# A change to a kernel

A Trainium2 kernel in raw Bass. Each change is traced through the code before it is run; then its result is given, and at the end why.

## The inputs

From the reference program:

~~~python
kernel_name = 'mk_seq_preln_d1_jaxref_r8_15c86d'
~~~

The reference program's inputs, by name, type and shape:

~~~text
L0_attn_x: float32 [32, 256, 128]
L0_attn_W_hg: float32 [384, 128]
L0_attn_b_hg: float32 [384]
L0_attn_W_out: float32 [128, 192]
L0_attn_b_out: float32 [128]
L0_attn_h0: float32 [192]
L0_ffn_ln1_g: float32 [128]
L0_ffn_ln1_b: float32 [128]
L0_ffn_ln2_g: float32 [128]
L0_ffn_ln2_b: float32 [128]
L0_ffn_Wq: float32 [128, 128]
L0_ffn_Wk: float32 [128, 128]
L0_ffn_Wv: float32 [128, 128]
L0_ffn_Wo: float32 [128, 128]
L0_ffn_Wg: float32 [128, 8]
L0_ffn_W1: float32 [8, 128, 512]
L0_ffn_b1: float32 [8, 512]
L0_ffn_W2: float32 [8, 512, 128]
L0_ffn_b2: float32 [8, 128]
~~~

## The kernel

This version passes the check below. Parts that the changes do not touch are left out, as marked.

~~~python
from contextlib import ExitStack
import numpy as np
import concourse.bass as bass
from concourse import mybir
ALU = mybir.AluOpType
ACT = mybir.ActivationFunctionType
AX = mybir.AxisListType
F32 = mybir.dt.float32
F16 = mybir.dt.float16
I32 = mybir.dt.int32
U32 = mybir.dt.uint32
P = 128
D = 128
NB, SL = 32, 256
T = NB * SL
NT = T // P
NG = NT // 4
DI = 192
HC = DI // 2
H, DH = 16, 8
NE, F = 8, 512
FC = F // P
BS = 256
HB, HN, HG = NB // 2, NT // 2, NG // 2
HBLK = -(-(T // BS + NE - 1) // 4) * 4
NBLK = 2 * HBLK
EPS = 1e-5
MUL = 32.0
BIG = 3.0e38
C_ID = 0
C_MASK = C_ID + P
C_TRI = C_MASK + 5
C_KEY = C_TRI + P
C_END = C_KEY + NE
def constants():
# ... lines 36 to 53 left out
    c[:, C_KEY:C_KEY + NE] = NE - np.arange(NE)
    blocks = np.arange(NBLK, dtype=np.float32)[None]
    return c, sel.reshape(P, -1), blocks
def layer_kernel(nc, x, w_hg, b_hg, w_out, b_out, h0, g1, be1, g2, be2, wq, wk, wv, wo, wg, w1, b1,
                 w2, b2, const, const_sel, const_blk, out):
    x_tok = x.rearrange("b (m p) d -> p (b m) d", p=P)
    out_tok = out.rearrange("b (m p) d -> p (b m) d", p=P)
    xs = nc.dram_tensor("expert_in", (NBLK * BS, D), F32, kind="Internal").ap()
    ys = nc.dram_tensor("expert_out", (NBLK * BS, D), F32, kind="Internal").ap()
    ctx = ExitStack()
    with ctx:
        def sb(name, shape, dt=F32):
            return ctx.enter_context(nc.sbuf_tensor(name, shape, dt))
        def sem(name):
            return ctx.enter_context(nc.semaphore(name))
        bank = [ctx.enter_context(nc.psum_tensor(f"bank{k}", [P, 512], F32)) for k in range(8)]
        cst = sb("cst", [P, C_END])
        ident = cst[:, C_ID:C_ID + P]
        mask = [cst[:, C_MASK + j:C_MASK + j + 1] for j in range(5)]
        sel = sb("sel", [P, 5, 4, P], F16)
        blkn = sb("blkn", [1, NBLK])
        ones = sb("ones", [P, P])
        X = sb("X", [P, NT, D])
        HT = sb("HT", [P, T])
        MH = HT[:, :].rearrange("p (n d) -> p n d", d=D)
        Z = sb("Z", [P, NT, D])
        zflat = Z[:, :, :].rearrange("p n d -> p (n d)")
        mom = sb("mom", [P, 4, 6])
        ssum, sdif, sm2, sq = (sb(n, [P, 4]) for n in ("ssum", "sdif", "sm2", "sq"))
        mean, var, vare, rstd, var2, r12 = ([sb(f"{n}{s}", [P, 4]) for s in range(2)] for n in
                                            ("mean", "var", "vare", "rstd", "var2", "r12"))
        epsc = sb("epsc", [P, 4])
        mhalf = sb("mhalf", [P, 4])
        xh = [sb(f"xh{s}", [P, 4, D]) for s in range(2)]
        whg = sb("whg", [P, 4, HC])
        bhg = sb("bhg", [HC, 4])
        nbg = sb("nbg", [HC, 2])
        wout = sb("wout", [HC + 1, 2, D])
        h0s = sb("h0s", [HC, 2])
        h0g = sb("h0g", [HC, 2])
        h0t = sb("h0t", [HC, 2])
        aff = sb("aff", [P, 4])
        wqk = sb("wqk", [P, 2, D])
        wvo = sb("wvo", [P, 2, D])
# ... lines 98 to 102 left out
        KM = [sb(f"KM{s}", [P, 4, 4, SL], F16) for s in range(2)]
        VA = [sb(f"VA{s}", [P, 2, H, 32]) for s in range(2)]
        arena = sb("arena", [P, 6976])
        at = [0]
        def view(n, dt=F32):
            words = n if dt == F32 else n // 2
            v = arena[:, at[0]:at[0] + words]
            at[0] += words
            assert at[0] <= 6976
            return v if dt == F32 else v.bitcast(dt)
        def flat4(buf):
            return buf[:, :, :].rearrange("p a d -> p (a d)")
        def gate_view(k, s):
            return zflat[0:HC, (2 * k + s) * 1024:(2 * k + s + 1) * 1024].rearrange("p (u t) -> p u t", u=2)
# ... lines 117 to 120 left out
        htb = [view(SL) for _ in range(2)]
        two = flat4(xh[1]).bitcast(F16)
        hi = [view(512, F16), two[:, 0:512]]
        lo = [view(512, F16), two[:, 512:1024]]
        KA = view(1024, F16).rearrange("p (g t) -> p g t", g=4)
        QA = [v.rearrange("p (g t) -> p g t", g=4) for v in (view(1024, F16), flat4(xh[0]).bitcast(F16))]
        QM = [view(1024, F16).rearrange("p (g t) -> p g t", g=4) for _ in range(2)]
        nmax = view(2 * H).rearrange("p (t h) -> p t h", t=2)
        nmt = [view(SL, F16) for _ in range(2)]
        PT = [view(512) for _ in range(4)]
        CT = view(1024).rearrange("p (g t) -> p g t", g=4)
        rden = view(2 * H).rearrange("p (t h) -> p t h", t=2)
        CN = view(2 * D).rearrange("p (t d) -> p t d", t=2)
        CNT = view(SL)
        at[0] = 0
        MT = [view(512) for _ in range(2)]
        at[0] = 1024
        lg, key, oh1, oh2, l2, ohs, cum, dst, prd = (view(HN * NE) for _ in range(9))
        m1, m2, r1, r2, w_1, w_2, dif, d1f, d2f = (view(HN) for _ in range(9))
        tot, off, nblk, endb, cnti = (view(NE) for _ in range(5))
# ... lines 141 to 147 left out
        XB = [view(2 * D).rearrange("p (h d) -> p h d", h=2) for _ in range(4)]
        xm = view(BS)
        xmh = [view(BS, F16) for _ in range(2)]
        xml = [view(BS, F16) for _ in range(2)]
        G32 = [view(FC * BS) for _ in range(2)]
        GH = [view(FC * BS, F16) for _ in range(2)]
        GL = [view(FC * BS, F16) for _ in range(2)]
        YB = [view(2 * D).rearrange("p (h d) -> p h d", h=2) for _ in range(2)]
        at[0] = 0
        gat = [view(2 * D).rearrange("p (k d) -> p k d", k=2) for _ in range(8)]
        gat1 = Z[:, :, :].rearrange("p (n k) d -> p n k d", k=2)
        ob = [view(4 * D).rearrange("p (n d) -> p n d", n=4) for _ in range(2)]
        cmb = view(D)
        params_in = sem("params_in")
        bias_ready = sem("bias_ready")
        x_in = [sem(f"x_in{k}") for k in range(2)]
        dve_own = sem("dve_own")
        pool_own = sem("pool_own")
        zero_ready = sem("zero_ready")
        rows_clear = sem("rows_clear")
        ones_ready = sem("ones_ready")
        row_ones = sem("row_ones")
        preset = sem("preset")
        norm1 = sem("norm1")
        rs1 = sem("rs1")
        xh1 = sem("xh1")
        tp1 = sem("tp1")
        xt_ready = sem("xt_ready")
        hg_done = sem("hg_done")
        act_gates = sem("act_gates")
        relu_done = sem("relu_done")
        g_ready = sem("g_ready")
        v_ready = sem("v_ready")
        scan_done = sem("scan_done")
        y_done = sem("y_done")
        x1_ready = sem("x1_ready")
        norm3 = sem("norm3")
        rs3 = sem("rs3")
        xh3 = sem("xh3")
        z_ready = sem("z_ready")
        tp3 = sem("tp3")
        ht_ready = sem("ht_ready")
        htb_ready = sem("htb_ready")
        qk_done = sem("qk_done")
        v_done = sem("v_done")
        hi_ready = sem("hi_ready")
        lo_ready = sem("lo_ready")
        va_ready = sem("va_ready")
        selk_done = sem("selk_done")
        ka_ready = sem("ka_ready")
        km_ready = sem("km_ready")
        selq_done = sem("selq_done")
# ... lines 200 to 218 left out
        norm5 = sem("norm5")
        rs5 = sem("rs5")
        xh5 = sem("xh5")
        tp5 = sem("tp5")
        mt_ready = sem("mt_ready")
        mh_ready = sem("mh_ready")
        base_ready = sem("base_ready")
        lg_done = sem("lg_done")
# ... lines 227 to 240 left out
        gl_ready = sem("gl_ready")
        down_done = sem("down_done")
        yb_ready = sem("yb_ready")
        yb_out = [sem(f"yb_out{k}") for k in range(2)]
        gat_in = [sem(f"gat_in{k}") for k in range(8)]
        gat1_in = sem("gat1_in")
        comb = sem("comb")
        o_out = [sem(f"o_out{k}") for k in range(2)]
        den_ready = sem("den_ready")
        xm_own = sem("xm_own")
        gh_own = sem("gh_own")
        cmb_own = sem("cmb_own")
        NPAR = 19
        def flat(ap):
            return ap.rearrange("p a d -> p (a d)")
        def tile(buf, n):
            return flat(buf[:, bass.ds(n, 1), :])
        def tiles(buf, i):
            return buf[:, bass.ds(4 * i, 4), :]
        def cols(buf, i, n):
            return buf[:, bass.ds(i * n, n)]
        def used(eng, sem_, n):
            if not isinstance(n, int) or n >= 1:
                eng.wait_ge(sem_, n)
        def two_by_two(eng, n, body, lo=0):
            for i in range(2 * (lo == 0)):
                body(i, i)
            with eng.Fori(max(lo // 2, 1), n // 2) as r:
                for s in range(2):
                    body(2 * r + s, s)
        def peeled(eng, n, body):
            body(1, 1)
            body(2, 0)
            with eng.Fori(1, (n - 2) // 2) as r:
                for s in range(2):
                    body(2 * r + 1 + s, 1 - s)
        def sequences(eng, first, body):
            last = first + HB - 1
            body(first, 0, tail=False)
            body(first + 1, 1)
            with eng.Fori(first // 2 + 1, first // 2 + HB // 2 - 1) as r:
                for s in range(2):
                    body(2 * r + s, s)
            body(last - 1, 0, front=False)
            body(last, 1, front=False, nxt=False)
        def skewed(eng, n, first, second, lo=0):
            first(lo, 0)
            for i in range(2 * (lo == 0)):
                first(i + 1, 1 - i)
                second(i, i)
            with eng.Fori(max(lo // 2, 1), (n - 2) // 2) as r:
                for s in range(2):
                    first(2 * r + s + 1, 1 - s)
                    second(2 * r + s, s)
            first(n - 1, 1)
            second(n - 2, 0)
            second(n - 1, 1)
        def blocks(eng, first, body, second_half=None):
            for b in range(first, 4):
                body(b, b % 4)
            cut = HBLK // 4 - 2
            for r0, r1 in ((1, cut), (cut, NBLK // 4 - 2)) if second_half else ((1, NBLK // 4 - 2),):
                if second_half and r0 == cut:
                    second_half()
                with eng.Fori(r0, r1) as r:
                    for q in range(4):
                        body(4 * r + q, q)
            for b in range(NBLK - 8, NBLK):
                body(b, b % 4)
        def exists(b):
            return not isinstance(b, int) or 0 <= b < NBLK
        block = ctx.enter_context(nc.Block())
        @block.sync
        def _(sp):
            def par(dst, src):
                sp.dma_start(dst, src).then_inc(params_in, 16)
            def load_x(i, s):
                sp.dma_start(tiles(X, i), x_tok[:, bass.ds(4 * i, 4), :]).then_inc(x_in[s], 16)
            load_x(0, 0)
            load_x(1, 1)
            par(cst[:, :], const)
            par(sel[:, :, :, :].rearrange("p a g c -> p (a g c)"), const_sel)
            par(blkn[:, :], const_blk)
            par(whg[:, :, :], w_hg.rearrange("d (k c) -> d k c", c=HC))
            par(bhg[:, :], b_hg)
            par(wout[0:HC, :, :], w_out.rearrange("(u c) d -> c u d", c=HC))
            par(wout[HC:HC + 1, 1, :], b_out)
            par(h0s[:, :], h0)
            par(aff[:, 0:1], g1)
            par(aff[:, 1:2], be1)
            par(aff[:, 2:3], g2)
            par(aff[:, 3:4], be2)
            par(wqk[:, 0, :], wq)
            par(wqk[:, 1, :], wk)
            par(wvo[:, 0, :], wv)
            par(wvo[:, 1, :], wo)
            par(wgs[:, :], wg)
            par(b1s[:, :], b1)
            par(b2s[:, :, :], b2.rearrange("(a e) d -> a e d", a=1).broadcast_to([P, NE, D]))
            with sp.Fori(1, NG // 2) as r:
                for s in range(2):
                    sp.wait_ge(x_in[s], 16 * r)
                    load_x(2 * r + s, s)
            sp.wait_ge(zero_ready, 1)
            rows = NBLK * BS // P
            xz = xs.rearrange("(p r) d -> p (r d)", r=rows)
            for k in range(rows * D // 512):
                sp.dma_start(xz[:, 512 * k:512 * k + 512], zero).then_inc(rows_clear, 16)
            for k in range(2 * NE):
                if k >= 2:
                    sp.wait_ge(wsplit, 2 * (k - 1))
                e = k % NE
                if k < NE:
                    sp.dma_start(wst[k % 2][:, :], w1[e]).then_inc(wst_in[k % 2], 16)
                else:
                    sp.dma_start(wst[k % 2][:, :].rearrange("p (c f) -> p c f", c=FC),
                                 w2[e].rearrange("(c f) d -> f c d", f=P)).then_inc(wst_in[k % 2], 16)
            def store_block(b, s):
                sp.wait_ge(yb_ready, b + 1)
                sp.dma_start(ys[bass.ds(b * BS, BS), :].rearrange("(h p) d -> p h d", p=P), YB[s])\
                  .then_inc(yb_out[s], 16)
            blocks(sp, 0, lambda b, q: store_block(b, q % 2))
            for i in range(NG):
                sp.wait_ge(comb, 4 * i + 4)
                sp.dma_start(out_tok[:, 4 * i:4 * i + 4, :], ob[i % 2]).then_inc(o_out[i % 2], 16)
            for s in range(2):
                sp.wait_ge(o_out[s], 16 * NG // 2)
        @block.gpsimd
        def _(pool):
# ... lines 370 to 378 left out
            pool.wait_ge(preset, 4)
            def rsqrt(i, s, ready, done):
                pool.wait_ge(ready, i + 1)
                nc.gpsimd.tensor_tensor(rstd[s][:, :], vare[s][:, :], mhalf[:, :], ALU.pow).then_inc(done, 1)
            two_by_two(pool, NG, lambda i, s: rsqrt(i, s, norm1, rs1))
            def values_step(i, s):
                for u in range(2):
                    pool.wait_ge(g_ready, 2 * i + u + 1)
                    nc.gpsimd.tensor_tensor(zg[s][:, u, :], zg[s][:, u, :], hv[s][:, u, :], ALU.mult)\
                        .then_inc(v_ready, 1)
            two_by_two(pool, NG, values_step)
            def rsqrt_twice(i, s):
                rsqrt(i, s, norm3, pool_own)
                k = 5 * i + 2
                pool.wait_ge(pool_own, k + 1)
                nc.gpsimd.tensor_tensor(var2[s][:, :], var[s][:, :], rstd[s][:, :], ALU.mult).then_inc(pool_own, 1)
                pool.wait_ge(pool_own, k + 2)
                nc.gpsimd.tensor_tensor(var2[s][:, :], var2[s][:, :], rstd[s][:, :], ALU.mult).then_inc(pool_own, 1)
                pool.wait_ge(pool_own, k + 3)
                nc.gpsimd.tensor_tensor(var2[s][:, :], var2[s][:, :], epsc[:, :], ALU.add).then_inc(pool_own, 1)
                pool.wait_ge(pool_own, k + 4)
                nc.gpsimd.tensor_tensor(r12[s][:, :], var2[s][:, :], mhalf[:, :], ALU.pow).then_inc(pool_own, 1)
                pool.wait_ge(pool_own, k + 5)
                nc.gpsimd.tensor_tensor(r12[s][:, :], r12[s][:, :], rstd[s][:, :], ALU.mult).then_inc(rs3, 1)
            two_by_two(pool, NG, rsqrt_twice)
            def slice_step(b, s):
                nc.gpsimd.tensor_copy(htb[s], cols(HT, b, SL)).then_inc(htb_ready, 1)
# ... lines 406 to 417 left out
            def next_slice(b, s):
                pool.wait_ge(v_done, b - 1)
                slice_step(b, s)
# ... lines 421 to 423 left out
            def norm5_step(i, s):
                rsqrt(i, s, norm5, rs5)
                nc.gpsimd.tensor_tensor(tiles(X, i), tiles(X, i), tiles(Z, i), ALU.add).then_inc(base_ready, 1)
            def scatter(n):
                for k in range(2):
                    pool.indirect_dma_start(xs, bass.IndirectOffsetOnAxis(idx[:, k, n:n + 1], 0),
                                            MH[:, n, :], None).then_inc(scattered[n // HN], 16)
            two_by_two(pool, HG, norm5_step)
            pool.wait_ge(lg_done, HG)
            next_slice(HB, 0)
            next_slice(HB + 1, 1)
            pool.wait_ge(mh_ready, HG)
            pool.wait_ge(idx_ready, 1)
            for n in range(HN):
# ... lines 438 to 441 left out
            two_by_two(pool, NG, norm5_step, lo=HG)
            pool.wait_ge(mh_ready, NG)
            pool.wait_ge(idx_ready, 2)
            for n in range(HN, NT):
                scatter(n)
            pool.wait_ge(base_ready, NG)
            for half in range(2):
                for s in range(2):
                    pool.wait_ge(yb_out[s], 8 * HBLK * (half + 1))
                for n in range(half * HN, half * HN + HN):
                    if n >= HN + 8:
                        pool.wait_ge(comb, n - 7)
                    for k in range(2):
                        to, done = (gat[n % 8], gat_in[n % 8]) if half else (gat1[:, n], gat1_in)
                        pool.indirect_dma_start(to[:, k, :], None, ys[0:HBLK * BS * (half + 1), :],
                                                bass.IndirectOffsetOnAxis(idx[:, k, n:n + 1], 0))\
                            .then_inc(done, 16)
        @block.scalar
        def _(act):
            def copy(dst, src):
                return nc.scalar.activation(dst, src, ACT.Copy)
            def evac1(i, s):
                act.wait_ge(tp1, i + 1)
                copy(cols(HT, i, 512), bank[6 + s][:, :]).then_inc(xt_ready, 1)
            two_by_two(act, NG, evac1)
            act.wait_ge(bias_ready, 1)
            nc.scalar.activation(h0g[:, :], h0s[:, :], ACT.Sigmoid).then_inc(act_gates, 1)
            def gates(i, s):
                used(act, scan_done, 4 * (i - 1))
                for u in range(2):
                    act.wait_ge(hg_done, 2 * i + u + 1)
                    H_, G_ = bank[2 * u][0:HC, :], bank[2 * u + 1][0:HC, :]
                    nc.scalar.activation(zg[s][:, u, :], G_, ACT.Sigmoid, bias=bhg[:, 2 + u:3 + u])
                    nc.scalar.activation(ag[s][:, u, :], G_, ACT.Sigmoid, bias=nbg[:, u:u + 1], scale=-1.0)
                    nc.scalar.activation(sh[s][:, u, :], H_, ACT.Sigmoid, bias=bhg[:, u:u + 1])\
                        .then_inc(act_gates, 1)
            gates(0, 0)
            peeled(act, NG, gates)
            gates(NG - 1, 1)
            def evac3(i, s):
                act.wait_ge(tp3, i + 1)
                nc.scalar.activation(cols(HT, i, 512), bank[6 + s][:, :], ACT.Identity,
                                     bias=aff[:, 1:2], scale=aff[:, 0:1]).then_inc(ht_ready, 1)
            two_by_two(act, NG, evac3)
            def front_hi(n, s):
                act.wait_ge(qk_done, n + 1)
                copy(hi[s], bank[7][:, :]).then_inc(hi_ready, 1)
            def front_ka(n):
                used(act, km_ready, n)
                for half in range(2):
                    act.wait_ge(selk_done, 2 * n + half + 1)
                    nc.scalar.activation(flat(KA[:, 2 * half:2 * half + 2, :]), bank[6 + half][:, :],
                                         ACT.Identity, bias=mask[4]).then_inc(ka_ready, 1)
            def front_qa(n, s):
                for half in range(2):
                    act.wait_ge(selq_done, 2 * n + half + 1)
                    copy(flat(QA[s][:, 2 * half:2 * half + 2, :]), bank[6 + half][:, :]).then_inc(qa_ready, 1)
            def front_qm(n, s, half):
                act.wait_ge(selm_done, 2 * n + half + 1)
                copy(flat(QM[s][:, 2 * half:2 * half + 2, :]), bank[7 - half][:, :]).then_inc(qm_ready, 1)
            def exp_step(b, c):
                act.wait_ge(st_done, 16 * b + c + 1)
                used(act, pv_done, 16 * b + c - 3)
                nc.scalar.activation(PT[c % 4], bank[2 + c % 2][:, :], ACT.Exp, scale=DH ** -0.5)\
                    .then_inc(exp_done, 1)
            def ctx_evac(b, pair):
                act.wait_ge(pv_done, 16 * b + 8 * pair + 8)
                used(act, ctt_done, 2 * b)
                copy(flat(CT[:, 2 * pair:2 * pair + 2, :]), bank[4 + pair][:, :]).then_inc(ct_ready, 1)
            def attention(b, s, front=True, nxt=True, tail=True):
                for c in range(16):
# ... lines 513 to 516 left out
                        front_qm(b, s, 1)
                    if front and c == 6:
                        front_hi(b + 2, s)
                    if front and c == 8:
                        front_ka(b + 2)
                    if front and c == 9:
                        front_qa(b + 2, s)
                    if c == 10:
                        ctx_evac(b, 0)
                    if nxt and c == 12:
                        front_qm(b + 1, 1 - s, 0)
            def evac5(i, s):
                act.wait_ge(tp5, i + 1)
                used(act, lg_done, i - 1)
                nc.scalar.activation(MT[s], bank[6 + s][:, :], ACT.Identity,
                                     bias=aff[:, 3:4], scale=aff[:, 2:3]).then_inc(mt_ready, 1)
            for half in range(2):
                first = half * HB
                if half:
                    act.wait_ge(route_done, 1)
                for s in range(2):
                    front_hi(first + s, s)
                    front_ka(first + s)
                    front_qa(first + s, s)
                    if s == 0:
# ... lines 542 to 549 left out
            def load_block(b, q):
                act.dma_start(XB[q], xs[bass.ds(b * BS, BS), :].rearrange("(h p) d -> p h d", p=P))\
                  .then_inc(xb_in[q], 16)
            def x_hi(b, q):
                s = q % 2
                act.wait_ge(tp7, b + 1)
                if exists(b + 4):
                    load_block(b + 4, q)
                used(act, up_done, b - 1)
                nc.scalar.activation(xmh[s], bank[s][:, 0:BS], ACT.Identity,
                                     bias=aff[:, 3:4], scale=aff[:, 2:3]).then_inc(xmh_ready, 1)
            def gelu(b, s):
                e = act.value_load(blke[0:1, bass.ds(b, 1)], min_val=0, max_val=NE - 1)
                act.wait_ge(up_done, b + 1)
                used(act, gl_ready, b - 1)
                for c in range(FC):
                    last = nc.scalar.activation(G32[s][:, BS * c:BS * c + BS],
                                                bank[2 + 2 * s + c // 2][:, BS * (c % 2):BS * (c % 2) + BS],
                                                ACT.Gelu_apprx_tanh, bias=b1s[:, bass.ds(e * FC + c, 1)])
                last.then_inc(gelu_done, 1)
            def experts(b, q):
                if exists(b + 3):
                    x_hi(b + 3, (q + 3) % 4)
                if exists(b + 2):
                    gelu(b + 2, q % 2)
            act.wait_ge(scattered[0], 32 * HN)
            for q in range(4):
                load_block(q, q)
            blocks(act, -3, experts, second_half=lambda: act.wait_ge(scattered[1], 32 * HN))
        @block.vector
        def _(dve):
            V = nc.vector
            count = [0]
            for s in range(2):
                V.memset(ot[s][HC:HC + 1, :, :], 1.0).then_inc(row_ones, 1)
            dve.wait_ge(params_in, 16 * NPAR)
            V.tensor_scalar(nbg[:, :], bhg[:, 2:4], -1.0, None, ALU.mult)
            V.tensor_scalar(h0t[:, :], h0s[:, :], 0.0, None, ALU.max).then_inc(bias_ready, 1)
            for s in range(2):
                V.memset(KM[s][:, :, :, :].rearrange("p g j t -> p (g j t)").bitcast(F32), 0.0)
            def moments(i, s, buf, base, done):
                k = base + 3 * i
                for t in range(4):
                    last = V.bn_stats(mom[:, t, :], tile(buf, 4 * i + t))
                last.then_inc(dve_own, 1)
                dve.wait_ge(dve_own, k + 1)
                V.tensor_tensor(ssum[:, :], mom[:, :, 1], mom[:, :, 4], ALU.add)
                V.tensor_tensor(sdif[:, :], mom[:, :, 1], mom[:, :, 4], ALU.subtract)
                V.tensor_tensor(sm2[:, :], mom[:, :, 2], mom[:, :, 5], ALU.add).then_inc(dve_own, 1)
                dve.wait_ge(dve_own, k + 2)
                V.tensor_scalar(mean[s][:, :], ssum[:, :], 0.5, None, ALU.mult)
                V.scalar_tensor_tensor(sq[:, :], sdif[:, :], 0.25, sdif[:, :], ALU.mult, ALU.mult)
                V.tensor_scalar(sm2[:, :], sm2[:, :], 1.0 / D, None, ALU.mult).then_inc(dve_own, 1)
                dve.wait_ge(dve_own, k + 3)
                V.tensor_tensor(var[s][:, :], sm2[:, :], sq[:, :], ALU.add)
                V.scalar_tensor_tensor(vare[s][:, :], sm2[:, :], EPS, sq[:, :], ALU.add, ALU.add).then_inc(done, 1)
            def normed(i, s, buf, rs, done, dst=None, src=None):
                for t in range(4):
                    last = V.tensor_scalar(xh[s][:, t, :] if dst is None else tile(dst, 4 * i + t),
                                           tile(buf, 4 * i + t), mean[s][:, t:t + 1],
                                           (src or rstd)[s][:, t:t + 1], ALU.subtract, ALU.mult)
                if done is not None:
                    last.then_inc(done, 1)
            def moments1(i, s):
                dve.wait_ge(x_in[s], 8 * (i - s) + 16)
                moments(i, s, X, 0, norm1)
            def normed1(i, s):
                dve.wait_ge(rs1, i + 1)
                used(dve, tp1, i - 1)
                normed(i, s, X, rs1, xh1)
            skewed(dve, NG, moments1, normed1)
            own1 = 3 * NG
            dve.wait_ge(act_gates, 1)
            V.scalar_tensor_tensor(h0g[:, :], h0g[:, :], 0.5, h0t[:, :], ALU.min, ALU.add).then_inc(dve_own, 1)
            dve.wait_ge(dve_own, own1 + 1)
            def gates(i, s):
                for u in range(2):
                    dve.wait_ge(act_gates, 2 * i + u + 2)
                    V.tensor_scalar(hv[s][:, u, :], bank[2 * u][0:HC, :], bhg[:, u:u + 1], 0.0,
                                    ALU.add, ALU.max).then_inc(relu_done, 1)
                    dve.wait_ge(relu_done, 2 * i + u + 1)
                    V.scalar_tensor_tensor(hv[s][:, u, :], sh[s][:, u, :], 0.5, hv[s][:, u, :],
                                           ALU.min, ALU.add).then_inc(g_ready, 1)
            def scans(i, s):
                for u in range(2):
                    dve.wait_ge(v_ready, 2 * i + u + 1)
                    for b in range(2):
                        t = slice(SL * b, SL * b + SL)
                        V.tensor_tensor_scan(ot[s][0:HC, u, t], ag[s][:, u, t], zg[s][:, u, t],
                                             h0g[:, u:u + 1], ALU.mult, ALU.add).then_inc(scan_done, 1)
            def add_y(i, s):
                dve.wait_ge(y_done, i + 1)
                V.tensor_tensor(tiles(X, i), bank[4 + s][:, :].rearrange("p (n d) -> p n d", d=D),
                                tiles(X, i), ALU.add).then_inc(x1_ready, 1)
            def recurrence(i, s):
                gates(i, s)
                add_y(i - 1, 1 - s)
                scans(i, s)
            gates(0, 0)
            scans(0, 0)
            peeled(dve, NG, recurrence)
            recurrence(NG - 1, 1)
            add_y(NG - 1, 1)
            def moments3(i, s):
                dve.wait_ge(x1_ready, i + 1)
                moments(i, s, X, own1 + 1, norm3)
            def normed3(i, s):
                dve.wait_ge(rs3, i + 1)
                used(dve, tp3, i - 1)
                normed(i, s, X, rs3, xh3, src=r12)
                normed(i, s, X, rs3, z_ready, dst=Z)
            skewed(dve, NG, moments3, normed3)
            own3 = own1 + 1 + 3 * NG
            def front_lo(n, s):
                dve.wait_ge(hi_ready, n + 1)
                V.scalar_tensor_tensor(lo[s], hi[s], -1.0, bank[7][:, :], ALU.mult, ALU.add)\
                    .then_inc(lo_ready, 1)
            def front_v(n, s):
                dve.wait_ge(v_done, n + 1)
                used(dve, pv_done, 16 * (n - 1))
                V.tensor_copy(VA[s][:, :, :, 0:DH],
                              bank[6][:, 0:2 * D].rearrange("p (k h d) -> p k h d", k=2, d=DH))\
                    .then_inc(va_ready, 1)
            def front_mask(n, s):
                dve.wait_ge(ka_ready, 2 * n + 2)
                used(dve, st_done, 16 * (n - 1))
                for j in range(4):
                    last = V.tensor_scalar(KM[s][:, :, j, :], KA, mask[j], None, ALU.mult)
                last.then_inc(km_ready, 1)
            def max_chunk(n, c):
                g, qt, jp = c // 4, c // 2 % 2, c % 2
                dve.wait_ge(s_done, 16 * n + c + 1)
                V.tensor_reduce(nmax[:, qt, 4 * g + 2 * jp:4 * g + 2 * jp + 2],
                                bank[c % 2][:, :].rearrange("p (j t) -> p j t", j=2),
                                AX.X, ALU.max, negate=True).then_inc(max_done, 1)
                if c in (11, 15):
                    half, k = c // 15, H // 2 * (1 + c // 15)
                    dve.wait_ge(nmt_done, 2 * n + half + 1)
                    V.tensor_scalar(nmt[half][0:k, :], bank[6][0:k, 0:SL], 1.0 / MUL, None, ALU.mult)\
                        .then_inc(nmt_ready, 1)
            def tail_norm(m):
                for qt in range(2):
                    dve.wait_ge(ctt_done, 2 * m + qt + 1)
                    src = bank[6 + qt][:, :].rearrange("p (h r) -> p h r", r=32)
                    V.reciprocal(rden[:, qt, :], src[:, :, DH]).then_inc(den_ready, 1)
                    dve.wait_ge(den_ready, 2 * m + qt + 1)
                    V.tensor_tensor(CN[:, qt, :].rearrange("p (h d) -> p h d", d=DH), src[:, :, 0:DH],
                                    rden[:, qt, :, None].broadcast_to([P, H, DH]), ALU.mult)\
                        .then_inc(cn_ready, 1)
            def tail_copy(m):
                dve.wait_ge(cnt_done, m + 1)
                V.tensor_copy(CNT, bank[6][:, 0:SL]).then_inc(cnt_ready, 1)
            def tail_out(m):
                dve.wait_ge(wo_done, m + 1)
                z2 = Z[:, bass.ds(2 * m, 2), :]
                V.tensor_tensor(z2, bank[7][:, 0:2 * D].rearrange("p (n d) -> p n d", d=D), z2, ALU.add)\
                    .then_inc(x3_ready, 1)
# ... lines 707 to 721 left out
                    if nxt and c == 4:
                        front_v(n, 1 - s)
                    if front and c == 6:
                        front_lo(b + 2, s)
            dve.wait_ge(preset, 4)
            dve.wait_ge(ht_ready, NG)
            def moments5(i, s):
                dve.wait_ge(x3_ready, 2 * i + 2)
                moments(i, s, Z, base5, norm5)
            def normed5(i, s):
                dve.wait_ge(rs5, i + 1)
                used(dve, tp5, i - 1)
                normed(i, s, Z, rs5, xh5)
                normed(i, s, Z, rs5, mh_ready, dst=MH)
            k = [own3]
            def step(ins):
                ins.then_inc(dve_own, 1)
                k[0] += 1
                dve.wait_ge(dve_own, k[0])
            def by_tile(v):
                return v.rearrange("p (n e) -> p n e", e=NE)
            def by_expert(v):
                return v.rearrange("p (e n) -> p e n", e=NE)
            def over_e(v):
                return v[:, :, None].broadcast_to([P, HN, NE])
            keys = cst[:, None, C_KEY:C_KEY + NE].broadcast_to([P, HN, NE])
            def route(half):
                dve.wait_ge(lg_done, HG * (half + 1))
                dve.wait_ge(ones_ready, 1)
                step(V.tensor_copy(lg, bank[0][:, HN * NE * half:HN * NE * (half + 1)]))
                for src, oh, m, r in ((lg, oh1, m1, r1), (l2, oh2, m2, r2)):
                    step(V.tensor_reduce(m, by_tile(src), AX.X, ALU.max))
                    step(V.tensor_tensor(by_tile(key), by_tile(src), over_e(m), ALU.is_equal))
                    step(V.tensor_tensor(by_tile(key), by_tile(key), keys, ALU.mult))
                    step(V.tensor_reduce(r, by_tile(key), AX.X, ALU.max))
                    step(V.tensor_tensor(by_tile(oh), by_tile(key), over_e(r), ALU.is_equal))
                    if src is lg:
                        step(V.scalar_tensor_tensor(l2, oh1, -BIG, lg, ALU.mult, ALU.add))
                V.tensor_tensor(dif, m2, m1, ALU.subtract).then_inc(dif_ready, 1)
                step(V.tensor_tensor(by_expert(ohs).rearrange("p e n -> p n e"), by_tile(oh1), by_tile(oh2), ALU.add))
                V.tensor_reduce(tot, by_expert(ohs), AX.X, ALU.add).then_inc(tot_ready, 1)
                step(V.tensor_tensor_scan(cum, ones[:, 0:1].broadcast_to([P, HN * NE]), ohs, 0.0, ALU.mult, ALU.add))
                step(V.tensor_tensor(cum, cum, ohs, ALU.subtract))
                dve.wait_ge(cnt_sum, half + 1)
                step(V.tensor_scalar(cntn[:, :], bank[1][:, 0:NE], float(BS - 1), None, ALU.add))
                step(V.tensor_scalar(cntn[:, :], cntn[:, :], BS.bit_length() - 1, None, ALU.logical_shift_right))
                step(V.tensor_copy(nblk, cntn[:, :]))
                step(V.tensor_tensor_scan(endb, ones[:, 0:NE], nblk, float(HBLK * half), ALU.mult, ALU.add))
                step(V.tensor_tensor(off, endb, nblk, ALU.subtract))
                step(V.scalar_tensor_tensor(off, off, float(BS), bank[2][:, 0:NE], ALU.mult, ALU.add))
                step(V.tensor_tensor(off, off, by_expert(cum)[:, :, 0], ALU.subtract))
                step(V.tensor_tensor(by_expert(dst), by_expert(cum), off[:, :, None].broadcast_to([P, NE, HN]), ALU.add))
                for q, (oh, df) in enumerate(((oh1, d1f), (oh2, d2f))):
                    step(V.tensor_tensor(by_tile(prd), by_tile(oh), by_expert(dst).rearrange("p e n -> p n e"), ALU.mult))
                    step(V.tensor_reduce(df, by_tile(prd), AX.X, ALU.add))
                    last = V.tensor_copy(idx[:, q, HN * half:HN * (half + 1)], df)
                last.then_inc(idx_ready, 1)
                of_half = slice(HBLK * half, HBLK * (half + 1))
                step(V.tensor_tensor(blkc, blkn[:, of_half, None].broadcast_to([1, HBLK, NE]),
                                     endb[0:1, None, :].broadcast_to([1, HBLK, NE]), ALU.is_ge))
                step(V.tensor_reduce(blkf[:, :], blkc, AX.X, ALU.add))
                V.tensor_scalar(blke[:, of_half], blkf[:, :], float(NE - 1), None, ALU.min).then_inc(tab_ready, 1)
                tiles_ = slice(HN * half, HN * (half + 1))
                dve.wait_ge(exp6, half + 1)
                step(V.tensor_scalar(w_1, w_2, 1.0, None, ALU.add))
                step(V.reciprocal(wts[:, 0, tiles_], w_1))
                V.tensor_tensor(wts[:, 1, tiles_], w_2, wts[:, 0, tiles_], ALU.mult).then_inc(route_done, 1)
                for done in (idx_ready, tab_ready, route_done):
                    dve.wait_ge(done, half + 1)
# ... lines 791 to 808 left out
            def x_lo(b, s):
                dve.wait_ge(xmh_ready, b + 1)
                used(dve, xml_ready, b)
                V.tensor_scalar(xm, bank[s][:, 0:BS], aff[:, 2:3], aff[:, 3:4], ALU.mult, ALU.add)\
                    .then_inc(xm_own, 1)
                dve.wait_ge(xm_own, b + 1)
                V.tensor_tensor(xml[s], xm, xmh[s], ALU.subtract).then_inc(xml_ready, 1)
            def split(b, s):
                dve.wait_ge(gelu_done, b + 1)
                used(dve, down_done, b - 1)
                V.tensor_copy(GH[s], G32[s]).then_inc(gh_own, 1)
                dve.wait_ge(gh_own, b + 1)
                V.tensor_tensor(GL[s], G32[s], GH[s], ALU.subtract).then_inc(gl_ready, 1)
            def y_out(b, s):
                e = dve.value_load(blke[0:1, bass.ds(b, 1)], min_val=0, max_val=NE - 1)
                dve.wait_ge(down_done, b + 1)
                used(dve, yb_out[s], 8 * (b - s))
                V.tensor_tensor(YB[s], bank[6 + s][:, 0:2 * D].rearrange("p (h d) -> p h d", d=D),
                                b2s[:, bass.ds(e, 1), :].broadcast_to([P, 2, D]), ALU.add).then_inc(yb_ready, 1)
            def experts(b, q):
                if exists(b + 3):
                    x_lo(b + 3, (q + 1) % 2)
                if exists(b + 1):
                    split(b + 1, (q + 1) % 2)
                if exists(b - 1):
                    y_out(b - 1, (q + 1) % 2)
# ... lines 835 to 838 left out
            for n in range(NT):
                i = n // 4
                src = gat1[:, n] if n < HN else gat[n % 8]
                if n >= HN:
                    dve.wait_ge(gat_in[n % 8], 32 * ((n - HN) // 8 + 1))
                used(dve, comb, n)
                V.scalar_tensor_tensor(cmb, src[:, 0, :], wts[:, 0, n:n + 1], X[:, n, :],
                                       ALU.mult, ALU.add).then_inc(cmb_own, 1)
                if n % 4 == 0 and i >= 2:
                    dve.wait_ge(o_out[i % 2], 16 * (i // 2))
                dve.wait_ge(cmb_own, n + 1)
                V.scalar_tensor_tensor(ob[i % 2][:, n % 4, :], src[:, 1, :], wts[:, 1, n:n + 1], cmb,
                                       ALU.mult, ALU.add).then_inc(comb, 1)
        @block.tensor
        def _(pe):
            def mm(dst, lhsT, rhs, start=True, stop=True):
                return nc.tensor.matmul(dst, lhsT, rhs, start=start, stop=stop)
            def transposes(bk, src, done):
                for t in range(4):
                    last = nc.tensor.transpose(bk[:, P * t:P * t + P], src[:, t, :], ident)
                last.then_inc(done, 1)
            pe.wait_ge(params_in, 16 * NPAR)
            def tp1_step(i, s):
                pe.wait_ge(xh1, i + 1)
                used(pe, xt_ready, i - 1)
                transposes(bank[6 + s], xh[s], tp1)
            two_by_two(pe, NG, tp1_step)
            pe.wait_ge(row_ones, 2)
            def hidden_gate(i, s):
                pe.wait_ge(xt_ready, i + 1)
                for u in range(2):
                    used(pe, act_gates, 2 * i + u)
                    used(pe, relu_done, 2 * i + u - 1)
                    mm(bank[2 * u][0:HC, :], whg[:, u, :], cols(HT, i, 512))
                    mm(bank[2 * u + 1][0:HC, :], whg[:, 2 + u, :], cols(HT, i, 512)).then_inc(hg_done, 1)
            def y_step(i, s):
                pe.wait_ge(scan_done, 4 * i + 4)
                used(pe, x1_ready, i - 1)
                for t in range(4):
                    for u in range(2):
                        k = HC + u
                        last = mm(bank[4 + s][:, P * t:P * t + P], ot[s][0:k, u, P * t:P * t + P],
                                  wout[0:k, u, :], start=u == 0, stop=u == 1)
                last.then_inc(y_done, 1)
            skewed(pe, NG, hidden_gate, y_step)
            def tp3_step(i, s):
                pe.wait_ge(xh3, i + 1)
                used(pe, ht_ready, i - 1)
                transposes(bank[6 + s], xh[s], tp3)
            two_by_two(pe, NG, tp3_step)
            def banks_free(n):
                if n == 0:
                    pe.wait_ge(ht_ready, NG)
                elif n == HB:
                    pe.wait_ge(route_done, 1)
                else:
                    pe.wait_ge(qm_ready, 2 * n)
            def proj_qk(n, s, tail=False):
                pe.wait_ge(htb_ready, n + 1)
                if tail:
                    pe.wait_ge(x3_ready, n - 2)
                mm(bank[7][:, 0:SL], wqk[:, 0, :], htb[s])
                mm(bank[7][:, SL:2 * SL], wqk[:, 1, :], htb[s]).then_inc(qk_done, 1)
            def proj_v(n, s, tail=False, second=False):
                if tail:
                    pe.wait_ge(cnt_ready, n - 1)
                elif second:
                    pe.wait_ge(qa_ready, 2 * n + 2)
                for kt in range(2):
                    last = mm(bank[6][:, P * kt:P * kt + P], htb[s][:, P * kt:P * kt + P], wvo[:, 0, :])
                last.then_inc(v_done, 1)
            def rows(n, parts, bk, half, done):
                for gi in range(2):
                    g = 2 * half + gi
                    for k, (sl, src) in enumerate(parts):
                        last = mm(bk[:, SL * gi:SL * gi + SL], sel[:, sl, g, :], src,
                                  start=k == 0, stop=k == len(parts) - 1)
                last.then_inc(done, 1)
            q_, k_ = slice(0, SL), slice(SL, 2 * SL)
            def sel_k(n, s):
                pe.wait_ge(lo_ready, n + 1)
                used(pe, va_ready, n)
                for half in range(2):
                    rows(n, ((0, hi[s][:, k_]), (1, lo[s][:, k_])), bank[6 + half], half, selk_done)
            def sel_q(n, s):
                for half in range(2):
                    pe.wait_ge(ka_ready, 2 * n + half + 1)
                    rows(n, ((2, hi[s][:, q_]), (3, lo[s][:, q_])), bank[6 + half], half, selq_done)
            def s_chunk(n, s, c):
                g, qt, jp = c // 4, c // 2 % 2, c % 2
                if c == 0:
                    pe.wait_ge(km_ready, n + 1)
                if c % 8 == 0:
                    pe.wait_ge(qa_ready, 2 * n + c // 8 + 1)
                used(pe, max_done, 16 * n + c - 1)
                mm(bank[c % 2][:, :], QA[s][:, g, P * qt:P * qt + P],
                   KM[s][:, g, 2 * jp:2 * jp + 2, :]).then_inc(s_done, 1)
            def max_rows(n, half, front):
                pe.wait_ge(max_done, 16 * n + 8 * half + 8)
                if half == 0 and front:
                    pe.wait_ge(qa_ready, 2 * n + 3)
                k = H // 2 * (1 + half)
                for qt in range(2):
                    last = mm(bank[6][0:k, P * qt:P * qt + P], nmax[:, qt, 0:k], ident)
                last.then_inc(nmt_done, 1)
            def sel_m(n, s, half, front, tail=False):
                pe.wait_ge(nmt_ready, 2 * n + half + 1)
                if half == 0 and front:
                    pe.wait_ge(qa_ready, 2 * n + 4)
                elif half == 0 and tail:
                    pe.wait_ge(x3_ready, n - 1)
                rows(n, ((2, hi[s][:, q_]), (3, lo[s][:, q_]), (4, nmt[half])), bank[7 - half], half, selm_done)
            def st_chunk(b, s, c):
                g, kt, jp = c // 4, c // 2 % 2, c % 2
                if c % 8 == 0:
                    pe.wait_ge(qm_ready, 2 * b + c // 8 + 1)
                used(pe, exp_done, 16 * b + c - 1)
                for jj in range(2):
                    last = mm(bank[2 + c % 2][:, SL * jj:SL * jj + SL],
                              KM[s][:, g, 2 * jp + jj, P * kt:P * kt + P], QM[s][:, g, :])
                last.then_inc(st_done, 1)
# ... lines 960 to 972 left out
            def ctx_t(m, last=False):
                pe.wait_ge(ct_ready, 2 * m + 2)
                if last:
                    pe.wait_ge(x3_ready, m)
                else:
                    pe.wait_ge(qm_ready, 2 * m + 4)
                for qt in range(2):
                    for g in range(4):
                        last = nc.tensor.transpose(bank[6 + qt][:, P * g:P * g + P],
                                                   CT[:, g, P * qt:P * qt + P], ident)
                    last.then_inc(ctt_done, 1)
            def ctx_n(m):
                pe.wait_ge(cn_ready, 2 * m + 2)
                for qt in range(2):
                    last = nc.tensor.transpose(bank[6][:, P * qt:P * qt + P], CN[:, qt, :], ident)
                last.then_inc(cnt_done, 1)
            def ctx_o(m):
                pe.wait_ge(cnt_ready, m + 1)
                for qt in range(2):
                    last = mm(bank[7][:, P * qt:P * qt + P], CNT[:, P * qt:P * qt + P], wvo[:, 1, :])
                last.then_inc(wo_done, 1)
# ... lines 994 to 1032 left out
            def tp5_step(i, s):
                pe.wait_ge(xh5, i + 1)
                used(pe, mt_ready, i - 1)
                transposes(bank[6 + s], xh[s], tp5)
            def logits(i, s):
                pe.wait_ge(mt_ready, i + 1)
                for t in range(4):
                    last = mm(cols(bank[0], 4 * i + t, NE), MT[s][:, P * t:P * t + P], wgs[:, :])
                last.then_inc(lg_done, 1)
            for half in range(2):
# ... lines 1043 to 1067 left out
                mm(bank[1][:, 0:NE], ones[:, 0:P], tot)
                mm(bank[2][:, 0:NE], cst[:, C_TRI:C_TRI + P], tot).then_inc(cnt_sum, 1)
            pe.wait_ge(tab_ready, 2)
            pe.wait_ge(wsplit, 4 * NE)
            def block_t(b, q):
                pe.wait_ge(xb_in[q], 4 * (b - q) + 16)
                used(pe, xml_ready, b - 1)
                for h in range(2):
                    last = nc.tensor.transpose(bank[q % 2][:, P * h:P * h + P], XB[q][:, h, :], ident)
                last.then_inc(tp7, 1)
            def expert_of(b):
                return pe.value_load(blke[0:1, bass.ds(b, 1)], min_val=0, max_val=NE - 1)
            def part(w, e, c):
                return w[:, bass.ds(e, 1), P * c:P * c + P].rearrange("p a f -> p (a f)")
            def up(b, s):
                e = expert_of(b)
                pe.wait_ge(xml_ready, b + 1)
                used(pe, gelu_done, b - 1)
                for c in range(FC):
                    dst = bank[2 + 2 * s + c // 2][:, BS * (c % 2):BS * (c % 2) + BS]
                    mm(dst, part(w1h, e, c), xmh[s], stop=False)
                    mm(dst, part(w1h, e, c), xml[s], start=False, stop=False)
                    last = mm(dst, part(w1l, e, c), xmh[s], start=False)
                last.then_inc(up_done, 1)
            def down(b, s):
                e = expert_of(b)
                pe.wait_ge(gl_ready, b + 1)
                used(pe, yb_ready, b - 1)
                for h in range(2):
                    dst = bank[6 + s][:, P * h:P * h + P]
                    for c in range(FC):
                        x = slice(BS * c + P * h, BS * c + P * h + P)
                        mm(dst, GH[s][:, x], part(w2h, e, c), start=c == 0, stop=False)
                        mm(dst, GH[s][:, x], part(w2l, e, c), start=False, stop=False)
                        last = mm(dst, GL[s][:, x], part(w2h, e, c), start=False, stop=c == FC - 1)
                last.then_inc(down_done, 1)
            def experts(b, q):
                if exists(b + 3):
                    block_t(b + 3, (q + 3) % 4)
                if exists(b + 2):
                    up(b + 2, q % 2)
                if exists(b):
                    down(b, q % 2)
            blocks(pe, -3, experts)
def kernel(**inputs):
# ... lines 1113 to 1115 left out
    const, const_sel, const_blk = constants()
# ... lines 1117 to 1142 left out
    args = [nc.dram_tensor(k, v.shape, mybir.dt.from_np(v.dtype), kind="ExternalInput").ap()
            for k, v in arrays.items()]
    args.append(nc.dram_tensor("out", (NB, SL, D), F32, kind="ExternalOutput").ap())
# ... lines 1146 to 1148 left out
~~~

## The check

Each version is built for the chip and then run in the instruction-level simulator with its race detector on. The run must end, and the outputs must be finite and agree with the reference within bounds. A version can fail by a data race, a semaphore race, a deadlock, NaN or inf, wrong values, a read of memory that it has not written, or a refusal by the build. The simulator fills memory that was never written with NaN and refuses most reads of bytes that still belong to an earlier tile.

## Change 1, to the kernel above

~~~diff
--- before.py
+++ after.py
@@ -82,6 +82,7 @@
         ssum, sdif, sm2, sq = (sb(n, [P, 4]) for n in ("ssum", "sdif", "sm2", "sq"))
         mean, var, vare, rstd, var2, r12 = ([sb(f"{n}{s}", [P, 4]) for s in range(2)] for n in
                                             ("mean", "var", "vare", "rstd", "var2", "r12"))
+        nmr = [sb(f"nmr{s}", [P, 4]) for s in range(2)]
         epsc = sb("epsc", [P, 4])
         mhalf = sb("mhalf", [P, 4])
         xh = [sb(f"xh{s}", [P, 4, D]) for s in range(2)]
@@ -158,6 +159,7 @@
         gat1 = Z[:, :, :].rearrange("p (n k) d -> p n k d", k=2)
         ob = [view(4 * D).rearrange("p (n d) -> p n d", n=4) for _ in range(2)]
         cmb = view(D)
+        const_in = sem("const_in")
         params_in = sem("params_in")
         bias_ready = sem("bias_ready")
         x_in = [sem(f"x_in{k}") for k in range(2)]
@@ -184,6 +186,7 @@
         norm3 = sem("norm3")
         rs3 = sem("rs3")
         xh3 = sem("xh3")
+        nmr_ready = sem("nmr_ready")
         z_ready = sem("z_ready")
         tp3 = sem("tp3")
         ht_ready = sem("ht_ready")
@@ -250,7 +253,7 @@
         xm_own = sem("xm_own")
         gh_own = sem("gh_own")
         cmb_own = sem("cmb_own")
-        NPAR = 19
+        NPAR = 18
         def flat(ap):
             return ap.rearrange("p a d -> p (a d)")
         def tile(buf, n):
@@ -317,8 +320,8 @@
             def load_x(i, s):
                 sp.dma_start(tiles(X, i), x_tok[:, bass.ds(4 * i, 4), :]).then_inc(x_in[s], 16)
             load_x(0, 0)
+            sp.dma_start(cst[:, :], const).then_inc(const_in, 16)
             load_x(1, 1)
-            par(cst[:, :], const)
             par(sel[:, :, :, :].rearrange("p a g c -> p (a g c)"), const_sel)
             par(blkn[:, :], const_blk)
             par(whg[:, :, :], w_hg.rearrange("d (k c) -> d k c", c=HC))
@@ -479,6 +482,11 @@
             peeled(act, NG, gates)
             gates(NG - 1, 1)
             def evac3(i, s):
+                act.wait_ge(nmr_ready, i + 1)
+                for t in range(4):
+                    last = nc.scalar.activation(tile(Z, 4 * i + t), tile(X, 4 * i + t), ACT.Identity,
+                                                bias=nmr[s][:, t:t + 1], scale=rstd[s][:, t:t + 1])
+                last.then_inc(z_ready, 1)
                 act.wait_ge(tp3, i + 1)
                 nc.scalar.activation(cols(HT, i, 512), bank[6 + s][:, :], ACT.Identity,
                                      bias=aff[:, 1:2], scale=aff[:, 0:1]).then_inc(ht_ready, 1)
@@ -526,6 +534,8 @@
                     if nxt and c == 12:
                         front_qm(b + 1, 1 - s, 0)
             def evac5(i, s):
+                act.wait_ge(xh5, i + 1)
+                copy(tiles(MH, i), xh[s][:, :, :]).then_inc(mh_ready, 1)
                 act.wait_ge(tp5, i + 1)
                 used(act, lg_done, i - 1)
                 nc.scalar.activation(MT[s], bank[6 + s][:, :], ACT.Identity,
@@ -582,11 +592,6 @@
             count = [0]
             for s in range(2):
                 V.memset(ot[s][HC:HC + 1, :, :], 1.0).then_inc(row_ones, 1)
-            dve.wait_ge(params_in, 16 * NPAR)
-            V.tensor_scalar(nbg[:, :], bhg[:, 2:4], -1.0, None, ALU.mult)
-            V.tensor_scalar(h0t[:, :], h0s[:, :], 0.0, None, ALU.max).then_inc(bias_ready, 1)
-            for s in range(2):
-                V.memset(KM[s][:, :, :, :].rearrange("p g j t -> p (g j t)").bitcast(F32), 0.0)
             def moments(i, s, buf, base, done):
                 k = base + 3 * i
                 for t in range(4):
@@ -618,6 +623,10 @@
                 used(dve, tp1, i - 1)
                 normed(i, s, X, rs1, xh1)
             skewed(dve, NG, moments1, normed1)
+            dve.wait_ge(const_in, 16)
+            dve.wait_ge(params_in, 16 * NPAR)
+            V.tensor_scalar(nbg[:, :], bhg[:, 2:4], -1.0, None, ALU.mult)
+            V.tensor_scalar(h0t[:, :], h0s[:, :], 0.0, None, ALU.max).then_inc(bias_ready, 1)
             own1 = 3 * NG
             dve.wait_ge(act_gates, 1)
             V.scalar_tensor_tensor(h0g[:, :], h0g[:, :], 0.5, h0t[:, :], ALU.min, ALU.add).then_inc(dve_own, 1)
@@ -656,8 +665,10 @@
             def normed3(i, s):
                 dve.wait_ge(rs3, i + 1)
                 used(dve, tp3, i - 1)
+                used(dve, z_ready, i - 1)
+                V.scalar_tensor_tensor(nmr[s][:, :], mean[s][:, :], -1.0, rstd[s][:, :],
+                                       ALU.mult, ALU.mult).then_inc(nmr_ready, 1)
                 normed(i, s, X, rs3, xh3, src=r12)
-                normed(i, s, X, rs3, z_ready, dst=Z)
             skewed(dve, NG, moments3, normed3)
             own3 = own1 + 1 + 3 * NG
             def front_lo(n, s):
@@ -731,8 +742,8 @@
             def normed5(i, s):
                 dve.wait_ge(rs5, i + 1)
                 used(dve, tp5, i - 1)
+                used(dve, mh_ready, i - 1)
                 normed(i, s, Z, rs5, xh5)
-                normed(i, s, Z, rs5, mh_ready, dst=MH)
             k = [own3]
             def step(ins):
                 ins.then_inc(dve_own, 1)
@@ -857,12 +868,13 @@
                 for t in range(4):
                     last = nc.tensor.transpose(bk[:, P * t:P * t + P], src[:, t, :], ident)
                 last.then_inc(done, 1)
-            pe.wait_ge(params_in, 16 * NPAR)
+            pe.wait_ge(const_in, 16)
             def tp1_step(i, s):
                 pe.wait_ge(xh1, i + 1)
                 used(pe, xt_ready, i - 1)
                 transposes(bank[6 + s], xh[s], tp1)
             two_by_two(pe, NG, tp1_step)
+            pe.wait_ge(params_in, 16 * NPAR)
             pe.wait_ge(row_ones, 2)
             def hidden_gate(i, s):
                 pe.wait_ge(xt_ready, i + 1)
~~~

### Trace

1. The hunks, in order.
- Adds `nmr` (two [P, 4] F32 tensors).
- Adds semaphores `const_in` and `nmr_ready`.
- `NPAR` goes from 19 to 18.
- SP: the `cst` load moves between `load_x(0, 0)` and `load_x(1, 1)` and counts on `const_in`.
- ACT `evac3`: four activations write `Z` from `X` with `nmr[s]` and `rstd[s]`, then `z_ready`.
- ACT `evac5`: copies `xh[s]` into `MH`, then `mh_ready`.
- DVE: the early `params_in` wait, `nbg` and `h0t` move behind `skewed(dve, NG, moments1, normed1)`; the two `KM` memsets disappear.
- DVE `normed3`: computes `nmr[s]`, waits on `z_ready`, drops the `Z` pass.
- DVE `normed5`: waits on `mh_ready`, drops the `MH` pass.
- PE: waits on `const_in` before `tp1_step`, on `params_in` after it.

2. Parameter count. The remaining `par` calls are sel, blkn, whg, bhg, two for wout, h0s, four for aff, two for wqk, two for wvo, wgs, b1s, b2s. That is 1+1+1+1+2+1+4+2+2+1+1+1 = 18. The wait is 16 * 18 for the full sum, so no intermediate value is relied upon. `const_in` carries a single DMA and is waited on at 16. The Trainium skill on DMA says that only the full 16 means the data has landed, and both waits respect that.

3. Could an engine read parameters too early now? `tp1_step` uses only `ident`, inside `cst`, covered by `const_in`. `hidden_gate` comes after PE's `params_in` wait. ACT reads `h0s`, `bhg`, `nbg` and `aff` only after `act.wait_ge(bias_ready, 1)`, and `bias_ready` follows DVE's `params_in` wait. `moments1` and `normed1` use X, means and `rstd` only. The moved block waits on nothing that ACT must first produce: `evac1` precedes the `bias_ready` wait and needs only `tp1`. No cycle there.

4. Does anything need the lost `KM` zeros? `front_mask` writes `KM[s][:, :, j, :]` for j = 0..3 on all 128 partitions, all four g and all 256 columns, which is the whole tensor. `s_chunk` waits `km_ready, n + 1` first. The definition of `zero` and the increment of `zero_ready` are left out; the removed memset carried no increment, so it signalled no reader itself. On the printed lines the memset was redundant.

5. `evac5` and `MH`. The removed pass computed the same normalisation that `normed` puts in `xh[s]`, so the copy has the right values. ACT waits `xh5, i + 1`; `normed5(i)` waits `mh_ready, i - 1`, meaning the copy of group i - 2 from the same slot is complete before `xh[s]` is rewritten. For i = 2 that is 1, for i = 15 it is 14. Later `hi[1]` and `lo[1]`, which alias `xh[1]`, follow ACT's wait for `route_done` or DVE's for `hi_ready`. Closed where lines are printed; `attention` and the interleaving around `evac5` are partly left out.

6. `z_ready` counts. Previously one increment per group from DVE; now one per group from ACT, on the last of four activations. The total stays NG = 16. `normed3(i)` waits `z_ready, i - 1`: none at i = 0 and 1, 1 at i = 2, 14 at i = 15. ACT gives count i - 1 after `nmr_ready` i - 1, which `normed3(i - 2)` issued. No cycle.

7. Is Z free when ACT writes it? `gate_view` puts gate buffers in `zflat`. `nmr_ready` follows `x1_ready`, then `y_done`, then `scan_done, 4 * i + 4`; all `add_y` calls precede the skewed loop on DVE. The scans, and the pool products feeding them, have finished. Values: (X - mean) * rstd equals X * rstd + (-mean * rstd), which is what `nmr` supplies. Operands are [P, 1] F32 slices, legal for ACT.

8. Who rewrites `nmr[s]` while ACT reads it? `normed3(i + 2)` writes it after `used(dve, z_ready, i + 1)`, so ACT's four reads of group i are complete. That closes `nmr`.

9. Who rewrites `rstd[s]` while ACT reads it? The writer is Pool: `rsqrt(i, s, norm3, pool_own)` waits only `pool.wait_ge(ready, i + 1)`, then writes `rstd[s]`. Earlier, the last readers of `rstd[s]` were DVE's `Z` pass and Pool itself, and `norm3` is raised by DVE after that pass in its queue. Now the reader is ACT.

10. Hand run with slot 0, groups 0 and 2. DVE order from `skewed`: moments3(0), moments3(1), normed3(0), moments3(2), normed3(1), moments3(3), normed3(2).
- normed3(0) waits `rs3` 1, raises `nmr_ready` to 1 and writes `xh[0]`. Its `z_ready` wait is skipped.
- ACT, on `nmr_ready` 1, starts four reads of `rstd[0]` for X tiles 0 to 3; it raises `z_ready` to 1 afterwards.
- DVE goes on to moments3(2): it waits `x1_ready` 3, long met, and its own `dve_own` counts, then raises `norm3` to 3.
- Pool, on `norm3` 3, overwrites `rstd[0]`.
Does any wait in that chain require `z_ready` 1? The first wait for it is in normed3(2), after moments3(2) has raised `norm3`. Pool's other waits are on `pool_own`, its own counter.

11. Could another path close it? `tp3` reaches DVE only in normed3, and PE's `ht_ready` wait belongs to tp3_step(i + 2), which needs `xh3` from normed3(i + 2). All come after Pool's write. A middle trip, i = 8: normed3(8) waits `z_ready` 7, covering group 6; moments3(10) then lets Pool write `rstd[0]`, while group 8's ACT reads are covered by no count. The last such pair is 13 and 15, in slot 1, with the same gap. The Trainium skill's architecture page says that engines run in parallel and synchronise only through semaphores, so usual timing is no order.

12. Is the phase-five use exposed too? There `normed5` reads `rstd` on DVE itself, and `norm5` follows it on that queue, so ACT no longer touches it.

13. Weighing. Parameter waits, `KM`, `MH`, `nmr` and the semaphore totals close on the printed lines. The new ACT read of `rstd[s]` is not ordered before Pool's write two groups later, on every pair of groups in the third phase. Values may well come out right under common timing, but the missing edge itself should be reported by the race detector. The forecast is a data race on `rstd`.

Verdict before the run: it fails with a data race (chance of passing: 6 in 100).

### Result

The version failed with a data race.

~~~text
RaceCondition: Single-core race (core 0)
WRITE(rstd0) without proper synchronization with prior op READ(rstd0) which is Activation instruction #114, but this WRITE is only synchronized with Activation instructions through #113.
Prior Instruction I-1584 : ACT Activation wait:S[nmr_ready]>=1 out=[dt.float32@Z_set:[[8192, 128], [1, 128]]] in=[dt.float32@X_set:[[8192, 128], [1, 128]], dt.float32@nmr0_set:[[4, 128], [1, 1]], dt.float32@rstd0_set:[[4, 128], [1, 1]], 0] func=ActivationFunctionType.Identity 
Current Instruction I-398 :  PL TensorTensor wait:S[norm3]>=R[Pool_tmp_395] out=[dt.float32@rstd0_set:[[4, 128], [1, 4]]] in=[dt.float32@vare0_set:[[4, 128], [1, 4]], dt.float32@mhalf_set:[[4, 128], [1, 4]]] op=AluOpType.pow  update:S[pool_own]++1
~~~

## Trying a fix

Steps 9 and 10 found this. The message's read of `rstd0` under `nmr_ready` >= 1 is the first activation of `evac3(0)`, ACT #114; its write under `norm3` is Pool's looped `rsqrt`, ordered only through ACT #113. Pool must wait for `z_ready` of group i - 2.

~~~diff
--- before.py
+++ after.py
@@ -392,4 +392,5 @@
             two_by_two(pool, NG, values_step)
             def rsqrt_twice(i, s):
+                used(pool, z_ready, i - 1)
                 rsqrt(i, s, norm3, pool_own)
                 k = 5 * i + 2
~~~

At group i Pool waits for `z_ready` i - 1, so the reads of group i - 2 are over; i = 0 and 1 skip it. That count needs `nmr_ready` i - 1 from `normed3(i - 2)`, which needs only earlier `rs3` counts, so no cycle forms. In phase five `ht_ready` NG precedes `norm5`. The remaining risk is a hidden second fault in left-out lines, likely around the dropped `KM` memsets or `params_in`; it looks modest. Chance of passing: 85 in 100.

The patched version passed the check.

The pass confirms that the added wait closes the `rstd` race; the patched version was not run on a chip. It cures the fault, giving up Pool's overlap with ACT's reads of group i - 2. The forecast's "needs only earlier `rs3` counts" is false: `normed3(i - 2)` also waits for `tp3` and `z_ready` i - 3, and ACT passes `tp3` i - 2 in `evac3(i - 3)` before it reaches `evac3(i - 2)`. All of these come from groups before i - 2, so no cycle arises. Its risk in left-out lines was a guess.

## Why change 1 failed

The deciding rule is from the Trainium skill's architecture page: engines synchronise only through semaphores.

Before the change, `normed(i, s, X, rs3, z_ready, dst=Z)` read `rstd` on DVE, ahead of the `moments3(i + 2)` that raises `norm3`, so `norm3` itself covered the read.

A chip has the same hazard: a late ACT read would scale group 0 by group 2's `rstd` (not run).

The trace in hindsight. Steps 9 and 10 decided it, and step 11 rightly found that no other path orders the write after the reads. Recounted: 18 parameters, NG = 16, counts 1 and 14, last pair 13 and 15. Steps 4 and 5 rest partly on left-out lines (`zero`, `attention`); the patched version adds only the Pool wait, so the removed memsets and the `MH` copy ran clean there in the simulator, which settles nothing about a chip.

To carry over. When a read of a buffer that is written again moves to another engine, find the next writer and check that some chain of waits orders that write after the new read; here the old wait on `norm3` covered only reads made on DVE and Pool.
